# A change to a kernel

A Trainium2 kernel in raw Bass. Each change is traced through the code before it is run; then its result is given, and at the end why.

## The kernel

This version passes the check below. Parts that the changes do not touch are left out, as marked.

~~~python
import math
from contextlib import ExitStack
import concourse.bass as bass
from concourse import mybir
ALU = mybir.AluOpType
ACT = mybir.ActivationFunctionType
AX = mybir.AxisListType
F32 = mybir.dt.float32
F16 = mybir.dt.float16
I32 = mybir.dt.int32
U8 = mybir.dt.uint8
BF16 = mybir.dt.bfloat16
ds = bass.ds
P = 128
EPS = 1e-5
PAD_DST = 30000
FAR = 20000.0
NEVER = 4.0e6
def build(nc, x, src, dst, rel, w_rel_t, b_rel_col, b_rel_row, w_ih_t, b_ih_col, b_hh_col, w1_t, b1_col, w2_t, b2_col,
          w3_t, b3_row, wr_row, br_one, f1, f1_col, f2, f2_row, out):
    N, D = x.shape
    E = src.shape[0]
    H = f1.shape[1]
    KC = D // P
    HC = H // P
    NB = -(-N // P)
    SIZES = (4, 4, 4, 4, 4, 3, 2)
    NS = len(SIZES)
    LAST = N - (NB - 1) * P
    TE = -(-E // P)
    TC = -(-(TE + 4) // P)
    TW = TC * P
    RQ = 8
    NSEL = max(1, int(0.5 * N)) - 1
    W = 2 * D
    HOT = 6
    A = 2 * NB
    CENTER = NB * P // 2
    OR = 6
    RR = 4
    KR, MORE_KEYS = 9, 7
    KEYS_ON = KR + MORE_KEYS
    NK = 8
    WIDE = 10
    GRAIN = 32
    KEYS = WIDE * A
    SLOT_PRICE = 0.09
    BITS = 4
    CAND = 1 << BITS
    ROUNDS = 32 // BITS
    SHARE = 5
    SCALE = 64.0
    AB = 8
    GT = 2
    PASSES = -(-TE // GT)
# ... lines 56 to 58 left out
    def blocks(s):
        return SIZES[s]
    def start_of(s):
        return sum(SIZES[:s])
    def super_of(b):
        return max(s for s in range(NS) if start_of(s) <= b)
    def reach(n, far=4.0):
        if n >= N:
            return TE, TE
        p = math.sqrt(n / N)
        middle, dev = E * p / P, far * math.sqrt(E * p * (1 - p)) / P
        return max(0, math.floor(middle - dev)), min(TE, math.ceil(middle + dev))
    def first_tile(b):
        return reach(b * P)[0]
    def end_tile(b):
        return reach((b + 1) * P)[1]
    TH = 4 * round(end_tile(HOT - 1) / 4)
    COLD = first_tile(HOT)
    NQ = -(-(TE - COLD) // 4)
    FIRST_BURSTS, LATER_BURST = 14, 7
    PAUSES = [4 * i for i in range(1, FIRST_BURSTS + 1)]
# ... lines 80 to 84 left out
        def moved(n, sign):
            d = n * P / E
            return max(0.0, d + sign * 3.3 * math.sqrt(d * (1 - d) / E))
# ... lines 88 to 90 left out
        before = N * (high ** 2 - max(0.0, high - moved(-i, 1)) ** 2)
# ... lines 92 to 114 left out
    def slots_of(nodes):
        return max(b for _, b in nodes) - min(a for a, _ in nodes)
    def widened(made):
        spare = NK * P - sum(slots_of(nodes) for _, _, nodes in made)
        assert spare >= 0
        while spare:
            before = spare
            for _, _, nodes in made:
                a, b = nodes[-1]
                if spare and b - a < WIDE and b == max(z for _, z in nodes) and slots_of(nodes) < P:
                    nodes[-1] = (a, b + 1)
                    spare -= 1
            assert spare < before
        return made
# ... lines 129 to 143 left out
    WINS = riffled(widened(windows()))
    NWIN = len(WINS)
    SLOT0 = [sum(slots_of(nodes) for _, _, nodes in WINS[:j]) for j in range(NWIN)]
    TILES = []
    for j, (t, c, nodes) in enumerate(WINS):
        base = SLOT0[j] - min(a for a, _ in nodes)
        TILES += [(t + i, base + a, base + b) for i, (a, b) in enumerate(nodes)]
    OFFSET = {t + i: a for t, _, nodes in WINS for i, (a, _) in enumerate(nodes)}
    WIDTH = {t: hi - lo for t, lo, hi in TILES}
# ... lines 153 to 166 left out
    PARTS = [part for j in range(NWIN) for part in cut(j)]
    HALVES = [[(p, max(lo, x), min(hi, y)) for p, (lo, hi) in enumerate(PARTS) if x < hi and y > lo] for _, x, y in TILES]
    FIRST_IN = [min(n for n in range(TH) if any(o == p for o, _, _ in HALVES[n])) for p in range(len(PARTS))]
    LAST_IN = [max(n for n in range(TH) if any(o == p for o, _, _ in HALVES[n])) for p in range(len(PARTS))]
    DONE = [max(LAST_IN[:p + 1]) for p in range(len(PARTS))]
    assert FIRST_IN == sorted(FIRST_IN) and all(DONE[p - 4] < FIRST_IN[p] for p in range(4, len(PARTS)))
    TICKS = [n for n in range(TH) if n % 4 == 3 or n in DONE]
    def ticked(n):
        return min(i for i, o in enumerate(TICKS) if o >= n) + 1
    def bank_wait(p):
        n = FIRST_IN[p]
        return n - 1 if n % 2 == 0 and n and (p < 4 or DONE[p - 4] < n - 1) else n
    def last_part(k):
        return max(p for p in range(len(PARTS)) if PARTS[p][0] < (k + 1) * P)
    REACH = [reach(n) for n in range(N + 1)]
    def spans():
        made, t = [], COLD
        for s in range(NS):
            end = REACH[min(N, (start_of(s) + blocks(s)) * P)][1]
            while t < end:
                base = max(HOT * P, min(n for n in range(N) if t < REACH[n + 1][1]))
                z = max(z for z in range(t + 1, end + 1) if max(n for n in range(N) if z - 1 >= REACH[n][0]) < base + P)
                if 0 < end - z < 5:
                    z = t + (end - t + 1) // 2
                made.append((base, t, z))
                t = z
        return made
    GW = spans()
    NG = len(GW)
    def span_of(t):
        return max(w for w in range(NG) if t >= GW[w][1])
    def own(w):
        return (GW[w + 1][0] if w + 1 < NG else N) - GW[w][0]
    def first_super(w):
        return super_of(GW[w][0] // P)
    def last_super(w):
        return super_of(min(NB - 1, (GW[w][0] + P - 1) // P))
    def spans_in(s):
        return [w for w in range(NG) if first_super(w) <= s <= last_super(w)]
    assert all(0 < own(w) <= P for w in range(NG)) and GW[0][0] == HOT * P and GW[-1][0] + P >= N
    def lowest(t):
        if t < TH:
            return GRAIN * min(b for b in range(HOT * P // GRAIN) if t < reach((b + 1) * GRAIN)[1] or (b + 1) * GRAIN == HOT * P)
        return GW[span_of(t)][0] if t < TE else 0
    def highest_hot(t):
        return GRAIN * (max(b for b in range(HOT * P // GRAIN) if t >= reach(b * GRAIN)[0]) + 1)
    def highest(t):
        if t < COLD:
            return highest_hot(t)
        return GW[span_of(t)][0] + P if t < GW[-1][1] else 2 * PAD_DST
    def segments(f, n):
        made = []
        for t in range(n):
            if made and made[-1][2] == f(t):
                made[-1][1] = t + 1
            else:
                made.append([t, t + 1, f(t)])
        return made
    LOWS = segments(lowest, TW)
    HIGHS = segments(highest, TW)
    OFFSETS = segments(lambda t: OFFSET[t], TH)
    WIDTHS = segments(lambda t: WIDTH[t], TH)
    N_CONSTS = 14
    N_BOUNDS = len(LOWS) + len(HIGHS) + len(OFFSETS) + len(WIDTHS)
    NH = super_of(HOT - 1) + 1
    def nodes_in(s, k):
        first, end = start_of(s) * P, min(start_of(s) + blocks(s), HOT) * P
        runs = [(lowest(t), highest_hot(t)) for t, x, y in TILES if x < (k + 1) * P and y > k * P]
        runs += [(k * P, (k + 1) * P)] if k < HOT else []
        made = []
        for lo, hi in sorted((max(first, lo), min(end, hi)) for lo, hi in runs):
            if lo < hi and made and lo <= made[-1][1]:
                made[-1] = (made[-1][0], max(hi, made[-1][1]))
            elif lo < hi:
                made.append((lo, hi))
        return made
    CHOSEN = [(s, k, lo, hi) for s in range(NH) for k in range(NK) for lo, hi in nodes_in(s, k)]
    SHORT = min([4] + [k for s, k, _, _ in CHOSEN if s])
    assert start_of(1) * P <= 512 and HOT <= start_of(2)
    CHUNKS = sorted((q, w) for w, (_, t, z) in enumerate(GW) for q in range((t - COLD) // 4, (z - 1 - COLD) // 4 + 1))
    FIRST_OF = {w: min(c for c, (_, o) in enumerate(CHUNKS) if o == w) for w in range(NG)}
    LAST_OF = {w: max(c for c, (_, o) in enumerate(CHUNKS) if o == w) for w in range(NG)}
    assert all(FIRST_OF[w] < LAST_OF[w] for w in range(NG))
    DONE_WITH = [max(c for c, (o, _) in enumerate(CHUNKS) if o == q) for q in range(NQ)]
    def tiles_of(c):
        q, w = CHUNKS[c]
        return (max(0, GW[w][1] - COLD - 4 * q), min(4, GW[w][2] - COLD - 4 * q))
    def quad_tiles(q):
        return min(4, TE - COLD - 4 * q)
    def landed_at(q):
        return sum(16 * quad_tiles(k) for k in range(q % RQ, q + 1, RQ))
    TURNS = PASSES * (HOT + NG) + 1
    def general_of(step):
        kind, i = step
        if kind == "hot":
            return i * P, P, i * 6 // (HOT + NG)
        return GW[i][0], own(i), (HOT + i) * 6 // (HOT + NG)
    HOMES = AB + 4 + NK - SHORT
    def free_behind(w):
        if w < AB + 4:
            return None
        if w < HOMES:
            return ("aggT", 1)
        return ("aggT", last_super(w - HOMES))
    with ExitStack() as ctx:
        def sb(name, shape, dt=F32):
            return ctx.enter_context(nc.sbuf_tensor(name, shape, dt))
        def sem(name):
            return ctx.enter_context(nc.semaphore(name))
        table = nc.dram_tensor("message_table", [2 * NB * P, W], F16).ap()
        X = sb("X", [P, NB, D])
        late = sb("late", [P, NB * D + 6 * 512 + HC * 512])
        Y = late[:, 0:NB * D].rearrange("p (t d) -> p t d", d=D)
        G = late[:, NB * D:NB * D + 6 * 512].rearrange("p (g n) -> p g n", g=6)
        big = late[:, NB * D + 6 * 512:NB * D + (6 + HC) * 512]
        T = late[:, 0:A * D].bitcast(F16).rearrange("p (a w) -> p a w", a=A)
        def both(t):
            return T.rearrange("p (r t) w -> p r t w", r=2)[:, :, t, :]
        assert A * D <= NB * D + (6 + HC) * 512
        half_a = sb("half_a", [P, KC * 3 * D + KC * H])
        WI = half_a[:, 0:KC * 3 * D].rearrange("p (c n) -> p c n", c=KC)
# ... lines 288 to 295 left out
        def n2T(s):
            return aggT if s == NS - 1 else fT
        def hidden_of(s):
            n = blocks(s) * P
            return G.rearrange("p g n -> p (g n)")[:, 0:HC * n].rearrange("p (c n) -> p c n", c=HC) if s == NS - 1 else hT
        def counts(k):
            half = half_a if k % 2 == 0 else half_b
            return half[:, 0:P * A // 2].bitcast(F16).rearrange("p (n a) -> p n a", a=A)
# ... lines 304 to 306 left out
        slot_row = half_a[:, 2 * TW + TH:2 * TW + TH + NK * P]
# ... lines 308 to 312 left out
        def pv(n, v=prep):
            return v[:, n * TW:(n + 1) * TW]
        src_i, dst_i, rel_i = pv(0, raw_i), pv(1, raw_i), pv(2, raw_i)
        dst_f, row_f = pv(3), pv(4)
        tmin_b = pv(5)
# ... lines 318 to 327 left out
        keyT = lists[:, TW:TW + TH]
# ... lines 329 to 333 left out
        def key_slot(t):
            i = t % KEYS_ON
            return oh_key[:, i * 512:(i + 1) * 512] if i < KR else spare_keys[i - KR]
# ... lines 337 to 340 left out
        iota16 = sb("iota16", [P, 512], F16)
# ... lines 342 to 344 left out
        WR = sb("WR", [P, 2, KC, D])
        more_sums = sb("more_sums", [P, NK - SHORT, D])
        def slot_sums(k):
            if k < SHORT:
                return fT[:, :, :].rearrange("p c n -> p (c n)")[:, k * D:(k + 1) * D]
            return more_sums[:, k - SHORT, :]
# ... lines 351 to 354 left out
        def agg(w):
            return sums_of[w % HOMES]
        chosen, used = {}, [0, 0]
        for i, (s, k, lo, hi) in enumerate(CHOSEN):
            home = (oh_key, oh_row)[s]
            chosen[i] = home[:, used[s]:used[s] + 2 * (hi - lo)].bitcast(F32)
            used[s] += 2 * (hi - lo)
        assert used[0] <= KR * 512 and used[1] <= RR * 4 * P
        def feat(t):
            return agg_ring[:, t % AB, :]
        bias_row = onehot[:, 0:4 * D].bitcast(F32)
        iota = sb("iota", [P, P])
        W1 = sb("W1", [P, KC, P])
        W2 = sb("W2", [P, P])
        W3 = sb("W3", [P, D])
        br_col = sb("br_col", [P, 4])
        bi = sb("bi", [P, 6])
        bh = sb("bh", [P, 6])
        bg = sb("bg", [P, 6])
        b1 = sb("b1", [P, 1])
        b2 = sb("b2", [P, 1])
# ... lines 376 to 380 left out
        ident = sb("ident", [P, P])
        ones = sb("ones", [P, P])
        pcol = sb("pcol", [P, 1])
        ones16 = sb("ones16", [P, P], F16)
        zeros16 = sb("zeros16", [P, P], F16)
        earlier = sb("earlier", [P, P], F16)
        st = sb("st", [P, 4, 6])
        mv = sb("mv", [P, NB, 2])
        ve = sb("ve", [P, NB])
        sd = sb("sd", [P, NB])
        rs = sb("rs", [P, NB])
        wcol = sb("wcol", [P, NB])
        tmm = sb("tmm", [P, 2, TC])
        slot_node = sb("slot_node", [P, NK])
        slot_own = sb("slot_own", [P, NK])
        bad = sb("bad", [P, 1])
        away = sb("away", [P, 3])
        plan = sb("plan", [1, 1], I32)
        g_rows = sb("g_rows", [P, GT, W], F16)
        g_hot = sb("g_hot", [P, GT, P], F16)
        pause_out = sb("pause_out", [P, 12, 4])
        g_index = sb("g_index", [P, GT], I32)
        mw = sb("mw", [P, NB])
        digits = sb("digits", [P, CAND], I32)
        digits_f = sb("digits_f", [P, ROUNDS, CAND])
        base = sb("base", [P, CAND], I32)
        shifted = sb("shifted", [P, ROUNDS, CAND], I32)
        flip = sb("flip", [P, CAND], I32)
        cand = sb("cand", [P, CAND], I32)
        cand_f = cand[:, :].bitcast(F32)
        tally = sb("tally", [P, CAND])
        digit = sb("digit", [P, 1], I32)
        found = sb("found", [P, 1], I32)
        found_f = found[:, :].bitcast(F32)
        sign = sb("sign", [P, 2], I32)
        pad_low = sb("pad_low", [P, 1])
        above = sb("above", [P, NB])
        n_above = sb("n_above", [P, 1])
        room = sb("room", [P, 1])
        equal = sb("equal", [P, NB], F16)
        shifts = [sb(f"shifts{i}", [P, 32 + NB]) for i in range(2)]
        equal_before = sb("equal_before", [P, NB], F16)
        AG = [ctx.enter_context(nc.psum_tensor(f"AG{i}", [P, 512], F32)) for i in range(2)]
        BIG = [ctx.enter_context(nc.psum_tensor(f"BIG{i}", [P, 512], F32)) for i in range(4)]
        SM = [ctx.enter_context(nc.psum_tensor(f"SM{i}", [P, 512], F32)) for i in range(2)]
        x_in = [sem(f"x_in{i}") for i in range(NS)]
        first_in = [sem(f"first_in{i}") for i in range(SIZES[0])]
        rel_in = sem("rel_in")
        summed = sem("summed")
        lows_done = sem("lows_done")
        edges_in = sem("edges_in")
# ... lines 432 to 435 left out
        consts = sem("consts")
        bounds_set = sem("bounds_set")
        ident_ready = sem("ident_ready")
# ... lines 439 to 444 left out
        sm_full = sem("sm_full")
# ... lines 446 to 478 left out
        big_items, sm_items, at = [], [], {}
        L2_BANKS = [SM[0], SM[1], AG[0], AG[1]]
        L2_ITEMS = NB
        def note(kind, key):
            lst = big_items if kind == "big" else sm_items
            at[(kind,) + key] = len(lst)
            lst.append(key)
        def down_parts(s):
            cuts = (0, 2, 4, 6, HC) if s < NS - 2 else (0, 3, 6, HC)
            return [range(a, z) for a, z in zip(cuts, cuts[1:])]
        steps_of = []
        PIECES = 25
        def piece(i):
            return range(A * i // PIECES, A * (i + 1) // PIECES)
        def bundles():
            fixed = []
            def downs(s, *js):
                return [("down", (s, j, h)) for j in js if s >= 0 and j < blocks(s) for h in range(len(down_parts(s)))]
            def hidden(s, lo, hi):
                return [("F1", (s, c)) for c in range(lo, hi)]
            def quarters(s, j, *pieces):
                return [("down", (s, j, h)) for h in pieces if s >= 0]
# ... lines 501 to 521 left out
        POINTS = {}
# ... lines 523 to 540 left out
        def chosen_time(s):
            return sum(hi - lo for o, _, lo, hi in CHOSEN if o == s) * KC * 4 / 2400
# ... lines 543 to 549 left out
            def land(q):
                while len(landed) <= q:
                    k = len(landed)
                    begin = max(landed[-1] if landed else 120.5, waited[k - RQ] + 3.0 if k >= RQ else 0.0)
                    landed.append(begin + 1.25 * quad_tiles(k) + (3.0 if k in PAUSES else 0.0))
                return landed[q]
# ... lines 556 to 588 left out
            def do(kind, s):
                nonlocal now
                starts.append(now)
                steps_of.append((kind, s))
                now += took(kind, s)
                ends[(kind, s)] = now
# ... lines 595 to 608 left out
            def blocked():
                w = CHUNKS[c][1]
                return LAST_OF[w] == c and free_behind(w) is not None and free_behind(w) not in ends
# ... lines 612 to 634 left out
        def other_orders():
            place = {step: i for i, step in enumerate(steps_of)}
            vector, scalar = [], []
            def ahead(i, lead, after=None):
                at_time = starts[i] - lead
                if after is not None:
                    at_time = max(at_time, starts[place[after] + 1])
                return at_time
            def late(end, *needed):
                return max(end, min([end + 8.0] + [starts[place[step]] - 4.0 for step in needed if step]))
            for t in range(TH):
                wait_at = place[("tile", t - t % 2)]
                vector.append((ahead(wait_at, 8.0, ("tile", t - KEYS_ON) if t >= KEYS_ON else None), 1, ("key", t)))
                if t % 4 == 0:
                    q = t // 4
                    i = place[("tile", max(0, t - 1))]
                    free = ("tile", 4 * (q - RR) + 3) if q >= RR else None
                    vector.append((ahead(i, 6.0, free), 0, ("rows", q)))
            for n in range(len(CHUNKS)):
                i = place[("chunk", max(0, n - 1))]
                vector.append((ahead(i, 5.0, ("chunk", n - OR) if n >= OR else None), 2, ("mask", n)))
            for i, (kind, s) in enumerate(steps_of):
# ... lines 657 to 700 left out
            def turn(s):
                for c in range(KC):
                    note("big", ("featT", s, c))
# ... lines 704 to 741 left out
        def share(s):
            return 1 if s == NS - 1 else 2
        def pairs(s):
            return -(-blocks(s) // 2)
        def pair(s, q):
            return min(2, blocks(s) - 2 * q)
        LISTS_AT, SLOTS_AT = 1, 2
        BIASES = {2: (0, 1), 4: (2, 3), 5: (4, 5, 6)}
# ... lines 750 to 754 left out
        for n, key in enumerate(big_items):
# ... lines 756 to 758 left out
        def _(sp):
            def load_x(s):
                lo, hi = start_of(s), min(start_of(s) + blocks(s), NB - 1)
                if hi > lo:
                    sp.dma_start(X[:, lo:hi, :], x[lo * P:hi * P, :].rearrange("(t p) d -> p t d", p=P)).then_inc(x_in[s], 16)
                if start_of(s) + blocks(s) == NB:
                    sp.wait_ge(pads_set, 1)
                    sp.dma_start(X[0:LAST, NB - 1, :], x[(NB - 1) * P:N, :]).then_inc(x_in[s], 16)
            for t in range(blocks(0)):
                sp.dma_start(X[:, t, :], x[t * P:(t + 1) * P, :]).then_inc(first_in[t], 16)
            load_x(1)
            full = E // P
            wide = full // P
            sp.wait_ge(pads_set, 4)
            for a, t in ((src, src_i), (dst, dst_i), (rel, rel_i)):
                t3 = t.rearrange("p (c e) -> p c e", c=TC)
                sp.dma_start(t3[:, 0:wide, :], a[0:wide * P * P].rearrange("(c p e) -> p c e", p=P, e=P)).then_inc(edges_in, 16)
                if full > wide * P:
                    sp.dma_start(t3[0:full - wide * P, wide, :],
# ... lines 778 to 788 left out
            for t, a in loads:
                sp.dma_start(t, a).then_inc(weights_in, 16)
            for s in range(NS):
                n = blocks(s)
                for r in range(2):
                    k = 2 * s + r
                    sp.wait_ge(lows_done, at[("sm", "L2", s, n - 1)] + 1)
                    row = (r * NB + start_of(s)) * P
                    sp.dma_start(table[row:row + n * P, :].rearrange("(t p) w -> p t w", p=P),
                                 T[:, r * NB + start_of(s):r * NB + start_of(s) + n, :]).then_inc(stored[k % 2], 16)
            sp.wait_ge(sm_full, at[("sm", "dense", NK - 2)] + 1)
            sp.dma_start(WI, w_ih_t.rearrange("(c p) n -> p c n", p=P)).then_inc(late_in[0], 16)
            sp.wait_ge(sm_full, at[("sm", "dense", NK - 1)] + 1)
            sp.dma_start(F1, f1.rearrange("(c p) n -> p c n", p=P)).then_inc(late_in[1], 16)
            sp.dma_start(F2, f2.rearrange("(c p) n -> p c n", p=P)).then_inc(late_in[2], 16)
            for n in range(NB):
                sp.wait_ge(out_ready, n + 1)
                if n < NB - 1:
                    sp.dma_start(out[n * P:(n + 1) * P, :], X[:, n, :]).then_inc(out_done, 16)
                else:
                    sp.dma_start(out[n * P:N, :], X[0:LAST, n, :]).then_inc(out_done, 16)
            sp.wait_ge(out_done, 16 * NB)
        @block.gpsimd
        def _(pool):
            nc.gpsimd.memset(X[:, NB - 1, :], 0.0).then_inc(pads_set, 1)
            nc.gpsimd.memset(src_i, 0).then_inc(pads_set, 1)
            nc.gpsimd.memset(rel_i, 0).then_inc(pads_set, 1)
            nc.gpsimd.memset(dst_i, PAD_DST).then_inc(pads_set, 1)
            nc.gpsimd.iota(iota[:, :], pattern=[[1, P]], base=0, channel_multiplier=0,
                           allow_small_or_imprecise_dtypes=True).then_inc(consts, 1)
            nc.gpsimd.iota(pcol[:, :], pattern=[[1, 1]], base=0, channel_multiplier=1,
                           allow_small_or_imprecise_dtypes=True).then_inc(consts, 1)
            nc.gpsimd.memset(ones[:, :], 1.0).then_inc(consts, 1)
            nc.gpsimd.iota(iota16[:, :], pattern=[[1, 512]], base=0, channel_multiplier=0,
                           allow_small_or_imprecise_dtypes=True).then_inc(consts, 1)
            for k in range(2):
                nc.gpsimd.iota(iota_b[:, k, :], pattern=[[1, P], [0, 4]], base=k * P - CENTER, channel_multiplier=0,
                               allow_small_or_imprecise_dtypes=True).then_inc(consts, 1)
            nc.gpsimd.iota(digits[:, :], pattern=[[1, CAND]], base=0, channel_multiplier=0).then_inc(consts, 1)
            nc.gpsimd.memset(flip[:, 0:CAND // 2], -1).then_inc(consts, 1)
            nc.gpsimd.memset(flip[:, CAND // 2:CAND], -2 ** 31).then_inc(consts, 1)
            for k in range(2):
                nc.gpsimd.memset(shifts[k][:, 0:32], 0.0).then_inc(consts, 1)
            nc.gpsimd.memset(ones16[:, :], 1.0).then_inc(consts, 1)
            nc.gpsimd.memset(zeros16[:, :], 0.0).then_inc(consts, 1)
            nc.gpsimd.iota(slot_own[:, :], pattern=[[P, NK]], base=0, channel_multiplier=1,
                           allow_small_or_imprecise_dtypes=True).then_inc(consts, 1)
            for t, made in ((low_t, LOWS), (high_t, HIGHS), (width_t, WIDTHS), (tile_low, OFFSETS)):
                for lo, hi, v in made:
                    nc.gpsimd.memset(t[:, lo:hi], float(v)).then_inc(bounds_set, 1)
            pool.wait_ge(plan_ready, 1)
            more = pool.value_load(plan[0:1, 0:1], min_val=0, max_val=PASSES)
# ... lines 841 to 882 left out
        def _(act):
            for t, a in ((WR[:, :, :, :], w_rel_t.rearrange("r (c p) n -> p r c n", p=P)), (br_col[:, :], b_rel_col),
                         (bias_row, b_rel_row.broadcast_to([P, 2 * D]))):
                act.dma_start(t, a).then_inc(rel_in, 16)
            def big(*key):
                n = at[("big",) + key]
                act.wait_ge(big_full, full_at[("big",) + key])
                return BIG[n % 4]
            def roots(n, lo, hi):
                act.wait_ge(var_ready, n)
                nc.scalar.activation(sd[:, lo:hi], ve[:, lo:hi], ACT.Sqrt).then_inc(std_ready, 1)
            def turn(s):
                for c in range(KC):
                    b = big("featT", s, c)
                    n = blocks(s) * P
                    nc.scalar.activation(fT[:, c, 0:n], b[:, 0:n], ACT.Copy).then_inc(big_free, 1)
# ... lines 899 to 903 left out
            for s in range(NS):
# ... lines 905 to 932 left out
                if s == SLOTS_AT:
                    b = big("slots")
                    nc.scalar.activation(slot_node[:, :], b[:, 0:NK], ACT.Copy).then_inc(big_free, 1)
            def evict(p):
                lo, hi = PARTS[p]
                for r in (lo // P, (hi - 1) // P):
                    if r >= 2 and (lo <= r * P < hi):
                        act.wait_ge(sm_full, at[("sm", "dense", r - 2)] + 1)
                act.wait_ge(counted, ticked(DONE[p]))
                b = BIG[at[("big", "window", p)] % 4]
                mid = min(hi, (lo // P + 1) * P)
# ... lines 944 to 989 left out
        def _(pe):
            def big(*key):
                n = at[("big",) + key]
                if n >= 4:
                    pe.wait_ge(big_free, n - 3)
                return BIG[n % 4]
            def sm(*key):
                n = at[("sm",) + key]
                if n < L2_ITEMS:
                    if n >= 4:
                        pe.wait_ge(summed, n - 3)
                    return L2_BANKS[n % 4]
                if n >= L2_ITEMS + 2:
                    pe.wait_ge(sm_free, n - L2_ITEMS - 1)
                return SM[n % 2]
            def read(*key):
                pe.wait_ge(big_free, at[("big",) + key] + 1)
            def turn(name, s, tile):
                for c in range(KC):
                    b = big(name, s, c)
                    for j in range(blocks(s)):
                        last = nc.tensor.transpose(b[:, j * P:(j + 1) * P], tile(j)[:, c * P:(c + 1) * P], ident[:, :])
                    last.then_inc(big_full, 1)
            def feat_turn(s):
                if s == 0:
                    pe.wait_ge(ident_ready, 1)
                pe.wait_ge(feat_ready, s + 1)
                turn("featT", s, lambda j: feat(start_of(s) + j))
# ... lines 1018 to 1063 left out
            def linear(bank, n, weight, data, depth):
                for k in range(depth):
                    last = nc.tensor.matmul(bank[:, 0:n], weight(k), data(k), start=(k == 0), stop=(k == depth - 1))
                last.then_inc(big_full, 1)
            def phase(kind, s):
# ... lines 1069 to 1102 left out
                elif kind == "W3":
                    read("W2", s)
                    for q in range(pairs(s)):
                        b = sm("W3", s, q)
                        for j in range(pair(s, q)):
                            t = 2 * q + j
                            last = nc.tensor.matmul(b[:, j * D:(j + 1) * D], aggT[:, 1, t * P:(t + 1) * P], W3[:, :],
                                                    start=True, stop=True)
                        last.then_inc(sm_full, 1)
                elif kind == "n2T":
                    pe.wait_ge(n2_ready, s + 1)
                    turn("n2T", s, lambda j: n2[:, j, :])
            def hidden(s, c):
                if s == 0 and c == 0:
                    pe.wait_ge(late_in[1], 16)
                if c == 0:
                    read("n2T", s, KC - 1)
                n = blocks(s) * P
                linear(big("F1", s, c), n, lambda k: F1[:, k, c * P:(c + 1) * P], lambda k: n2T(s)[:, k, 0:n], KC)
            def down(s, j, h):
# ... lines 1123 to 1133 left out
                if h == len(down_parts(s)) - 1 and (j % k == k - 1 or j == blocks(s) - 1):
                    last.then_inc(sm_full, 1)
            def pick(r):
                pe.wait_ge(cand_ready, r + 1)
                w = SHARE * CAND
                for i in range(NB // SHARE):
                    last = nc.tensor.matmul(AG[1][:, 0:w], ones16[:, :], at_least[:, i * w:(i + 1) * w],
                                            start=(i == 0), stop=(i == NB // SHARE - 1))
                last.then_inc(cand_counted, 1)
            def ties():
                pe.wait_ge(cand_ready, ROUNDS + 1)
                nc.tensor.matmul(AG[1][:, 0:1], ones[:, :], n_above[:, :], start=True, stop=True)
                nc.tensor.matmul(AG[1][:, 64:64 + NB], earlier[:, :], equal[:, :], start=True, stop=False)
                nc.tensor.matmul(AG[1][:, 64:64 + NB], ones16[:, :], equal_before[:, :], start=False,
                                 stop=True).then_inc(cand_counted, 1)
            pe.wait_ge(lows_done, L2_ITEMS)
            pe.wait_ge(weights_in, 16 * N_LOADS)
# ... lines 1151 to 1173 left out
            def count(n):
# ... lines 1175 to 1182 left out
                if due:
                    pe.wait_ge(big_free, at[("big", "window", due[-1])] - 3)
                rows = oh_row[:, (n // 4 % RR) * 4 * P:(n // 4 % RR + 1) * 4 * P].rearrange("p (n t) -> p n t", t=4)
                for p, lo, hi in HALVES[n]:
# ... lines 1187 to 1190 left out
                if n in TICKS:
                    mm.then_inc(counted, 1)
            def dense(k, i):
                if i == 0:
                    read("window", last_part(k))
                    sm("dense", k)
                bank = SM[at[("sm", "dense", k)] % 2]
                for a in piece(i):
                    mm = nc.tensor.matmul(bank[:, :], counts(k)[:, :, a], T[:, a, :], start=(a == 0), stop=(a == A - 1),
                                          skip_group_check=True)
                if i == PIECES - 1:
                    mm.then_inc(sm_full, 1)
            def visit(c):
                q, w = CHUNKS[c]
# ... lines 1205 to 1240 left out
        def _(dve):
            steps = [0]
            def step(ins):
                steps[0] += 1
                ins.then_inc(v_step, 1)
                dve.wait_ge(v_step, steps[0])
            def sm(*key):
                n = at[("sm",) + key]
                dve.wait_ge(sm_full, n + 1)
                return SM[n % 2]
            dve.wait_ge(consts, 2)
            nc.vector.tensor_scalar(ident[:, :], iota[:, :], pcol[:, :], None, ALU.is_equal).then_inc(ident_ready, 1)
            def constants():
                dve.wait_ge(consts, N_CONSTS)
                nc.vector.tensor_scalar(earlier[:, :], iota[:, :], pcol[:, :], None, ALU.is_gt)
                for r in range(ROUNDS):
                    last = nc.vector.tensor_scalar(shifted[:, r, :], digits[:, :], 32 - BITS - BITS * r, None, ALU.logical_shift_left)
                step(last)
                nc.vector.tensor_copy(digits_f[:, 0, :], digits[:, :])
                nc.vector.tensor_copy(digits_f[:, 1:ROUNDS, :], shifted[:, 1:ROUNDS, :])
                step(nc.vector.tensor_tensor(cand[:, :], shifted[:, 0, :], flip[:, :], ALU.bitwise_xor))
                nc.vector.memset(cand[:, 0:1], 0)
                nc.vector.tensor_scalar(pad_low[:, :], pcol[:, :], float(LAST), -3e38, ALU.is_ge, ALU.mult)
            def ln(s):
# ... lines 1265 to 1281 left out
            def edge_lists():
# ... lines 1283 to 1288 left out
                dve.wait_ge(lists_ready, 1)
                dve.wait_ge(consts, N_CONSTS)
                for m in range(2):
                    for c in range(TC):
# ... lines 1293 to 1295 left out
            def add_bias(i):
                dve.wait_ge(sm_full, i + 1)
                nc.vector.tensor_tensor(sums[:, i % 4, :], L2_BANKS[i % 4][:, :], bias_row, ALU.add).then_inc(summed, 1)
            def low(i):
                dve.wait_ge(hi_ready, i + 1)
                t = both(i)
                nc.vector.scalar_tensor_tensor(t[:, :, D:W], sums[:, i % 4, :].rearrange("p (r d) -> p r d", r=2), 0.0,
                                               t[:, :, 0:D], ALU.max, ALU.subtract).then_inc(lows_done, 1)
            def lows(s):
                i, n = start_of(s), blocks(s)
                for j in range(n):
                    add_bias(i + j)
                    if j:
                        low(i + j - 1)
                low(i + n - 1)
            def make_windows():
                dve.wait_ge(bounds_set, N_BOUNDS)
                dve.wait_ge(big_free, at[("big", "spread", 3)] + 1)
                for j, (t, c, nodes) in enumerate(WINS):
                    first, k, m = min(a for a, _ in nodes), slots_of(nodes), len(nodes)
                    nc.vector.tensor_scalar(slot_row[:, SLOT0[j]:SLOT0[j] + k], iota[:, 0:k], tmin_b[:, c:c + 1], float(first),
                                            ALU.add, ALU.add)
                    last = nc.vector.tensor_scalar(tile_low[:, t:t + m], tile_low[:, t:t + m], tmin_b[:, c:c + 1], None, ALU.add)
                step(last)
                dve.sem_inc(slots_ready, 1)
                far = tmp[:, 0:TH]
                nc.vector.tensor_tensor(low_t[:, 0:TH], low_t[:, 0:TH], tile_low, ALU.max)
                step(nc.vector.scalar_tensor_tensor(far, tmax_b[:, 0:TH], float(HOT * P - 1), tile_low, ALU.min, ALU.subtract))
                nc.vector.tensor_tensor(far, far, width_t, ALU.is_ge)
                nc.vector.tensor_tensor(tmin_b, tmin_b, low_t, ALU.is_lt)
# ... lines 1326 to 1346 left out
            def biases(*supers):
                if supers[0] == 0:
                    dve.wait_ge(weights_in, 16 * N_LOADS)
                    nc.vector.tensor_tensor(bg[:, :], bi[:, :], bh[:, :], ALU.add).then_inc(bias_ready, 1)
                for s in supers:
                    t, n = start_of(s), blocks(s)
                    nc.vector.tensor_tensor(X[:, t:t + n, :], X[:, t:t + n, :],
                                            b3[:, :].unsqueeze(1).broadcast_to([P, n, D]), ALU.add)
# ... lines 1355 to 1371 left out
            def residual(s):
                for q in range(pairs(s)):
                    b = sm("W3", s, q)
                    k, a = pair(s, q), start_of(s) + 2 * q
                    step(nc.vector.tensor_tensor(X[:, a:a + k, :], X[:, a:a + k, :],
                                                 b[:, 0:k * D].rearrange("p (t d) -> p t d", d=D), ALU.add))
                    dve.sem_inc(sm_free, 1)
# ... lines 1379 to 1393 left out
            def weigh(s):
# ... lines 1395 to 1397 left out
                for j in range(nb):
                    nc.vector.tensor_tensor_reduce(out=junk[:, j * D:(j + 1) * D], in0=n2[:, j, :], in1=wr[:, :], scale=1.0,
                                                   scalar=0.0, op0=ALU.mult, op1=ALU.add,
                                                   accum_out=wcol[:, t0 + j:t0 + j + 1]).then_inc(v_step, 1)
                steps[0] += nb
                dve.wait_ge(v_step, steps[0])
# ... lines 1404 to 1408 left out
            def gates(s):
                n = blocks(s) * P
                dve.wait_ge(big_free, at[("big", "gate", s, 3)] + 1)
                nc.vector.tensor_tensor(G[:, 0:2, 0:n], G[:, 0:2, 0:n], G[:, 2:4, 0:n], ALU.mult).then_inc(c_ready, 1)
                dve.wait_ge(tc_ready, s + 1)
                dve.wait_ge(big_free, at[("big", "gate", s, 5)] + 1)
                nc.vector.tensor_tensor(hnT[:, :, 0:n], G[:, 4:6, 0:n], G[:, 2:4, 0:n], ALU.mult).then_inc(hn_ready, 1)
            def add(s, q):
                b = sm("F2", s, q)
                a = start_of(s) + share(s) * q
                k = min(share(s), start_of(s) + blocks(s) - a)
                nc.vector.tensor_tensor(Y[:, a:a + k, :], b[:, 0:k * D].rearrange("p (t d) -> p t d", d=D),
                                        fb2[:, :].unsqueeze(1).broadcast_to([P, k, D]), ALU.add).then_inc(sm_free, 1)
            def mark_candidates():
                nc.vector.tensor_tensor(at_least.rearrange("p (t k) -> p t k", k=CAND),
                                        wcol[:, :].unsqueeze(2).broadcast_to([P, NB, CAND]),
                                        cand_f.unsqueeze(1).broadcast_to([P, NB, CAND]), ALU.is_ge).then_inc(cand_ready, 1)
            def pick(r):
                dve.wait_ge(cand_counted, r + 1)
# ... lines 1428 to 1449 left out
            def ties():
# ... lines 1451 to 1453 left out
                for i, d in enumerate((1, 2, 4, 8, 16)):
                    a, z = shifts[i % 2], shifts[(i + 1) % 2]
                    step(nc.vector.tensor_tensor(z[:, 32:32 + NB], a[:, 32:32 + NB], a[:, 32 - d:32 - d + NB], ALU.add))
                nc.vector.tensor_copy(equal_before[:, :], shifts[1][:, 31:31 + NB]).then_inc(cand_ready, 1)
                add(NS - 2, 0)
                dve.wait_ge(cand_counted, ROUNDS + 1)
# ... lines 1460 to 1467 left out
            def general(point):
                first, n, _ = general_of(point)
                with dve.If(more > 0):
                    dve.reg_mov(column, 0)
                    with dve.Fori(0, more):
                        dve.wait_ge(g_used, dve.snap(turn_at, min_val=1, max_val=TURNS))
                        dve.sem_inc(g_seen, 1)
                        target = dstT[:, ds(dve.snap(column, min_val=0, max_val=TW - GT), GT)]
                        if n < P:
                            nc.vector.memset(g_hot[:, :, n:P], 0.0)
                        for i in range(GT):
                            last = nc.vector.tensor_scalar(g_hot[:, i, 0:n], iota[:, 0:n], target[:, i:i + 1], float(-first),
                                                           ALU.subtract, ALU.is_equal)
                        last.then_inc(g_masks, 1)
                        dve.reg_add(turn_at, turn_at, 1)
                        dve.reg_add(column, column, GT)
            def key(n):
                t, lo, hi = TILES[n]
                if n == 0:
                    dve.wait_ge(lows_done, NB)
                if n >= KEYS_ON:
                    dve.wait_ge(counted, ticked(n - KEYS_ON))
                made = nc.vector.tensor_scalar(key_slot(n)[:, 0:(hi - lo) * A], iota16[:, 0:(hi - lo) * A], keyT[:, t:t + 1],
                                               None, ALU.is_equal)
                if n % 2 or n == TH - 1:
                    made.then_inc(keys_made, 1)
            def rows(q):
                if q >= RR:
                    dve.wait_ge(counted, ticked(4 * (q - RR) + 3))
                t, to = TILES[4 * q][0], (q % RR) * 4 * P
                nc.vector.tensor_tensor(oh_row[:, to:to + 4 * P].rearrange("p (n t) -> p n t", t=4),
                                        row16[:, t:t + 4].unsqueeze(1).broadcast_to([P, P, 4]),
                                        iota16[:, 0:4 * P].rearrange("p (n t) -> p n t", t=4), ALU.is_equal).then_inc(rows_made, 1)
            def dense_sum(k):
                bank = sm("dense", k)
                step(nc.vector.tensor_copy(slot_sums(k), bank[:, 0:D]))
                nc.vector.tensor_tensor(slot_sums(k), bank[:, D:W], slot_sums(k), ALU.add).then_inc(sm_free, 1)
            def choose():
                dve.wait_ge(counted, ticked(TH - 1))
                step(nc.vector.tensor_tensor(slot_node[:, :], slot_node[:, :], slot_own[:, :], ALU.subtract))
                step(nc.vector.scalar_tensor_tensor(slot_node[:, :], slot_node[:, :], away[:, 2:3], slot_own[:, :], ALU.mult,
                                                    ALU.add))
                for i, (s, k, lo, hi) in enumerate(CHOSEN):
                    first = start_of(s) * P
                    last = nc.vector.tensor_scalar(chosen[i], iota16[:, lo - first:hi - first], slot_node[:, k:k + 1],
                                                   float(-first), ALU.subtract, ALU.is_equal)
                last.then_inc(chosen_ready, 1)
            moved = [0]
            def mask(c):
                q, w = CHUNKS[c]
                lo, hi = tiles_of(c)
                if c == FIRST_OF[w]:
                    if w >= 2:
                        dve.wait_ge(oh_ready, LAST_OF[w - 2] + 1)
                    nc.vector.tensor_scalar(iota_b[:, w % 2, :], iota_b[:, w % 2, :],
                                            float(GW[w][0] - (GW[w - 2][0] if w >= 2 else w * P)), None, ALU.add).then_inc(nodes_ready, 1)
                    moved[0] += 1
                    dve.wait_ge(nodes_ready, moved[0])
# ... lines 1526 to 1528 left out
                nc.vector.tensor_tensor(onehot[:, (c % OR) * 4 * P:(c % OR + 1) * 4 * P].rearrange("p (n t) -> p n t", t=4)[:, :, lo:hi],
                                        dst16[:, t + lo:t + hi].unsqueeze(1).broadcast_to([P, P, hi - lo]),
                                        iota_b[:, w % 2, :].rearrange("p (n t) -> p n t", t=4)[:, :, lo:hi],
                                        ALU.is_equal).then_inc(oh_ready, 1)
            def close(w):
                dve.wait_ge(visited, LAST_OF[w] + 1)
                if free_behind(w) is not None:
                    dve.wait_ge(big_full, full_at[("big",) + free_behind(w) + (KC - 1,)])
                nc.vector.tensor_reduce(agg(w), AG[w % 2][:, :].rearrange("p (h d) -> p d h", h=2), AX.X,
                                        ALU.add).then_inc(agg_done, 1)
# ... lines 1539 to 1568 left out
            for t in range(NB):
                if t + 1 in last_adds:
                    add(*last_adds[t + 1])
                if t in last_adds:
                    dve.wait_ge(sm_free, at[("sm", "F2") + last_adds[t]] + 1 - L2_ITEMS)
                nc.vector.scalar_tensor_tensor(X[:, t, :], Y[:, t, :], mw[:, t:t + 1], X[:, t, :], ALU.mult,
                                               ALU.add).then_inc(out_ready, 1)
N_LOADS = 12
N_REL_LOADS = 3
N_EDGE_LOADS = 9
def kernel(**inputs):
# ... lines 1580 to 1583 left out
    D = a["x"].shape[1]
    def gates(w):
        return np.concatenate([w[0:D], w[2 * D:3 * D], w[3 * D:4 * D]])
    def cols(v):
        return v.reshape(-1, P).T
# ... lines 1589 to 1603 left out
    for name, v in laid.items():
        v = np.ascontiguousarray(v)
        arrays[f"in_{name}"] = v
        args.append(nc.dram_tensor(f"in_{name}", v.shape, mybir.dt.from_np(v.dtype), kind="ExternalInput").ap())
    args.append(nc.dram_tensor("out", a["x"].shape, F32, kind="ExternalOutput").ap())
# ... lines 1609 to 1612 left out
~~~

## The check

Each version is built for the chip and then run in the instruction-level simulator with its race detector on. The run must end, and the outputs must be finite and agree with the reference within bounds. A version can fail by a data race, a semaphore race, a deadlock, NaN or inf, wrong values, a read of memory that it has not written, or a refusal by the build. The simulator fills memory that was never written with NaN and refuses most reads of bytes that still belong to an earlier tile.

## Change 1, to the kernel above

~~~diff
--- before.py
+++ after.py
@@ -33,14 +33,14 @@
     RQ = 8
     NSEL = max(1, int(0.5 * N)) - 1
     W = 2 * D
-    HOT = 6
+    HOT = 7
     A = 2 * NB
     CENTER = NB * P // 2
     OR = 6
     RR = 4
-    KR, MORE_KEYS = 9, 7
+    KR, MORE_KEYS = 8, 7
     KEYS_ON = KR + MORE_KEYS
-    NK = 8
+    NK = 9
     WIDE = 10
     GRAIN = 32
     KEYS = WIDE * A
@@ -226,7 +226,7 @@
     HIGHS = segments(highest, TW)
     OFFSETS = segments(lambda t: OFFSET[t], TH)
     WIDTHS = segments(lambda t: WIDTH[t], TH)
-    N_CONSTS = 14
+    N_CONSTS = 13
     N_BOUNDS = len(LOWS) + len(HIGHS) + len(OFFSETS) + len(WIDTHS)
     NH = super_of(HOT - 1) + 1
     def nodes_in(s, k):
@@ -363,7 +363,6 @@
         def feat(t):
             return agg_ring[:, t % AB, :]
         bias_row = onehot[:, 0:4 * D].bitcast(F32)
-        iota = sb("iota", [P, P])
         W1 = sb("W1", [P, KC, P])
         W2 = sb("W2", [P, P])
         W3 = sb("W3", [P, D])
@@ -389,7 +388,7 @@
         ve = sb("ve", [P, NB])
         sd = sb("sd", [P, NB])
         rs = sb("rs", [P, NB])
-        wcol = sb("wcol", [P, NB])
+        wcol, mw, above = [keyT[:, i * NB:(i + 1) * NB] for i in range(3)]
         tmm = sb("tmm", [P, 2, TC])
         slot_node = sb("slot_node", [P, NK])
         slot_own = sb("slot_own", [P, NK])
@@ -400,7 +399,6 @@
         g_hot = sb("g_hot", [P, GT, P], F16)
         pause_out = sb("pause_out", [P, 12, 4])
         g_index = sb("g_index", [P, GT], I32)
-        mw = sb("mw", [P, NB])
         digits = sb("digits", [P, CAND], I32)
         digits_f = sb("digits_f", [P, ROUNDS, CAND])
         base = sb("base", [P, CAND], I32)
@@ -408,18 +406,17 @@
         flip = sb("flip", [P, CAND], I32)
         cand = sb("cand", [P, CAND], I32)
         cand_f = cand[:, :].bitcast(F32)
-        tally = sb("tally", [P, CAND])
+        tally = keyT[:, 3 * NB:3 * NB + CAND]
         digit = sb("digit", [P, 1], I32)
         found = sb("found", [P, 1], I32)
         found_f = found[:, :].bitcast(F32)
         sign = sb("sign", [P, 2], I32)
         pad_low = sb("pad_low", [P, 1])
-        above = sb("above", [P, NB])
         n_above = sb("n_above", [P, 1])
         room = sb("room", [P, 1])
-        equal = sb("equal", [P, NB], F16)
+        equal = keyT[:, 4 * NB:5 * NB].bitcast(F16)[:, 0:NB]
         shifts = [sb(f"shifts{i}", [P, 32 + NB]) for i in range(2)]
-        equal_before = sb("equal_before", [P, NB], F16)
+        equal_before = keyT[:, 5 * NB:6 * NB].bitcast(F16)[:, 0:NB]
         AG = [ctx.enter_context(nc.psum_tensor(f"AG{i}", [P, 512], F32)) for i in range(2)]
         BIG = [ctx.enter_context(nc.psum_tensor(f"BIG{i}", [P, 512], F32)) for i in range(4)]
         SM = [ctx.enter_context(nc.psum_tensor(f"SM{i}", [P, 512], F32)) for i in range(2)]
@@ -644,7 +641,8 @@
                 return max(end, min([end + 8.0] + [starts[place[step]] - 4.0 for step in needed if step]))
             for t in range(TH):
                 wait_at = place[("tile", t - t % 2)]
-                vector.append((ahead(wait_at, 8.0, ("tile", t - KEYS_ON) if t >= KEYS_ON else None), 1, ("key", t)))
+                vector.append((ahead(wait_at, 8.0, ("tile", TICKS[ticked(t - KEYS_ON) - 1]) if t >= KEYS_ON else None), 1,
+                               ("key", t)))
                 if t % 4 == 0:
                     q = t // 4
                     i = place[("tile", max(0, t - 1))]
@@ -796,7 +794,7 @@
                     row = (r * NB + start_of(s)) * P
                     sp.dma_start(table[row:row + n * P, :].rearrange("(t p) w -> p t w", p=P),
                                  T[:, r * NB + start_of(s):r * NB + start_of(s) + n, :]).then_inc(stored[k % 2], 16)
-            sp.wait_ge(sm_full, at[("sm", "dense", NK - 2)] + 1)
+            sp.wait_ge(sm_full, at[("sm", "dense", (NK - 1) // 2 * 2)] + 1)
             sp.dma_start(WI, w_ih_t.rearrange("(c p) n -> p c n", p=P)).then_inc(late_in[0], 16)
             sp.wait_ge(sm_full, at[("sm", "dense", NK - 1)] + 1)
             sp.dma_start(F1, f1.rearrange("(c p) n -> p c n", p=P)).then_inc(late_in[1], 16)
@@ -814,13 +812,11 @@
             nc.gpsimd.memset(src_i, 0).then_inc(pads_set, 1)
             nc.gpsimd.memset(rel_i, 0).then_inc(pads_set, 1)
             nc.gpsimd.memset(dst_i, PAD_DST).then_inc(pads_set, 1)
-            nc.gpsimd.iota(iota[:, :], pattern=[[1, P]], base=0, channel_multiplier=0,
+            nc.gpsimd.iota(iota16[:, :], pattern=[[1, 512]], base=0, channel_multiplier=0,
                            allow_small_or_imprecise_dtypes=True).then_inc(consts, 1)
             nc.gpsimd.iota(pcol[:, :], pattern=[[1, 1]], base=0, channel_multiplier=1,
                            allow_small_or_imprecise_dtypes=True).then_inc(consts, 1)
             nc.gpsimd.memset(ones[:, :], 1.0).then_inc(consts, 1)
-            nc.gpsimd.iota(iota16[:, :], pattern=[[1, 512]], base=0, channel_multiplier=0,
-                           allow_small_or_imprecise_dtypes=True).then_inc(consts, 1)
             for k in range(2):
                 nc.gpsimd.iota(iota_b[:, k, :], pattern=[[1, P], [0, 4]], base=k * P - CENTER, channel_multiplier=0,
                                allow_small_or_imprecise_dtypes=True).then_inc(consts, 1)
@@ -1249,10 +1245,10 @@
                 dve.wait_ge(sm_full, n + 1)
                 return SM[n % 2]
             dve.wait_ge(consts, 2)
-            nc.vector.tensor_scalar(ident[:, :], iota[:, :], pcol[:, :], None, ALU.is_equal).then_inc(ident_ready, 1)
+            nc.vector.tensor_scalar(ident[:, :], iota16[:, 0:P], pcol[:, :], None, ALU.is_equal).then_inc(ident_ready, 1)
             def constants():
                 dve.wait_ge(consts, N_CONSTS)
-                nc.vector.tensor_scalar(earlier[:, :], iota[:, :], pcol[:, :], None, ALU.is_gt)
+                nc.vector.tensor_scalar(earlier[:, :], iota16[:, 0:P], pcol[:, :], None, ALU.is_gt)
                 for r in range(ROUNDS):
                     last = nc.vector.tensor_scalar(shifted[:, r, :], digits[:, :], 32 - BITS - BITS * r, None, ALU.logical_shift_left)
                 step(last)
@@ -1313,7 +1309,7 @@
                 dve.wait_ge(big_free, at[("big", "spread", 3)] + 1)
                 for j, (t, c, nodes) in enumerate(WINS):
                     first, k, m = min(a for a, _ in nodes), slots_of(nodes), len(nodes)
-                    nc.vector.tensor_scalar(slot_row[:, SLOT0[j]:SLOT0[j] + k], iota[:, 0:k], tmin_b[:, c:c + 1], float(first),
+                    nc.vector.tensor_scalar(slot_row[:, SLOT0[j]:SLOT0[j] + k], iota16[:, 0:k], tmin_b[:, c:c + 1], float(first),
                                             ALU.add, ALU.add)
                     last = nc.vector.tensor_scalar(tile_low[:, t:t + m], tile_low[:, t:t + m], tmin_b[:, c:c + 1], None, ALU.add)
                 step(last)
@@ -1476,7 +1472,7 @@
                         if n < P:
                             nc.vector.memset(g_hot[:, :, n:P], 0.0)
                         for i in range(GT):
-                            last = nc.vector.tensor_scalar(g_hot[:, i, 0:n], iota[:, 0:n], target[:, i:i + 1], float(-first),
+                            last = nc.vector.tensor_scalar(g_hot[:, i, 0:n], iota16[:, 0:n], target[:, i:i + 1], float(-first),
                                                            ALU.subtract, ALU.is_equal)
                         last.then_inc(g_masks, 1)
                         dve.reg_add(turn_at, turn_at, 1)
~~~

### Trace

Step 1. The diff in order.
- Constants: `HOT` 6 to 7, `KR` 9 to 8 (so `KEYS_ON` 16 to 15), `NK` 8 to 9. These resize `oh_key`, `more_sums`, `slot_node`, `slot_own`, `slot_row`, `CHOSEN`, `GW` and `CHUNKS`.
- `N_CONSTS` 14 to 13.
- The buffer `iota` [P,P] F32 is removed.
- `wcol`, `mw`, `above`, `tally`, `equal`, `equal_before` become columns of `keyT`.
- `other_orders`: the key's earliest time follows the tile that raises the tick.
- Sync queue: the `WI` load waits for dense `(NK - 1) // 2 * 2`.
- Pool: the `iota` instruction is gone and `iota16` moves to the front.
- Vector: `ident`, `earlier`, `slot_row` and `g_hot` read `iota16`.

Step 2. Count of `consts`. In the new Pool order: iota16 1, pcol 2, ones 3, iota_b 5, digits 6, flip 8, shifts 10, ones16 11, zeros16 12, slot_own 13. This equals `N_CONSTS` 13. The increments come on completion. The Vector wait `dve.wait_ge(consts, 2)` needs iota16 and pcol, the first two increments of `consts` in the Pool queue, and both are exactly what `ident` reads. The Trainium skill's GPSIMD page warns that Pool cores are not a barrier to each other, but an instruction completes only when all eight cores have, and these two are the first increments of this semaphore.

Step 3. Does fp16 change the values? `ident` and `earlier` use integers 0..127, exact. `make_windows` reads `iota16[:, 0:k]` with k at most P, by `slots_of(nodes) < P` before widening; the arithmetic is fp32 and the output `slot_row` is F32. `general` reads `iota16[:, 0:n]` with n at most 128 and compares in fp32. The scalars `pcol`, `tmin_b` and `target` keep their own dtype, which the engine converts. The operands are SBUF and legal. Every printed use of `iota` is replaced; left-out lines cannot be checked.

Step 4. Sizes. `SIZES` sums to 25, so NB = 25 and A = 50; W = 512 with D = 256. `keyT` has TH columns. The new columns are wcol 0:25, mw 25:50, above 50:75, tally 75:91, equal 100:125 and equal_before 125:150. None overlap. Is TH at least 150? E is not printed. The first bursts of `PAUSES` reach 56 quads after COLD, which suggests TE of several hundred (at least about 500). HOT*P/N = 896/3200 gives a root of 0.53, so TH would be near 268. Even a TE of 300 would give about 160. The columns fit on any plausible size. `bitcast(F16)[:, 0:NB]` starts at a 4-byte word and holds 50 halves, 25 used.

Step 5. Is `keyT` dead when `wcol` is first written? The printed reader is `key(n)` on Vector: `keyT[:, t:t + 1]`. The writer of `wcol` is `weigh(s)` on Vector, from `n2`, downstream of the aggregation. `choose()` waits `counted, ticked(TH - 1)`, meaning every hot tile was counted, so every key had been made and its keyT read completed. The norm of a super comes after `choose` through `chosen_ready`. So the write follows the last read by a completed chain. `dstT` for `general` is not in the changed columns so far as the name shows; the exact lines of `lists` and whether it aliases something later are left out.

Step 6. Are all bytes of the new names written first? `wcol` gets column t0+j for each of the 25 blocks over all partitions. `equal`, `above`, `tally` and `mw` are written in `ties` and `pick`, partly left out, and the removed buffers had no Pool memset in the printed list. Stale key values would be overwritten just as fresh memory had to be.

Step 7. The key ring. `key(n)` for n = 15 waits `counted >= ticked(0)`, the tick at tile 3 or an earlier DONE. Slot n % 15 = 0 was last read by tile 0: closed. For n = 16, ticked(1) covers tile 1. In a middle case, n = 100 reuses slot 10 of key 85, and waits for ticked(85), at most tile 87. The last n, TH-1, waits for at most tile TH-13. The PE at pair (n, n+1) needs key n+1, whose wait is at tile n+1-15+3 = n-11 or earlier: no cycle. `key_slot` uses i < 8 in `oh_key` and 8..14 in `spare_keys[0..6]`, seven entries, matching `MORE_KEYS`. The order hunk makes the planned time agree with that wait, so rows or masks are not placed behind it wrongly.

Step 8. Counts halves. `counts(k)` uses half_a for even k, so with NK = 9 the last user of half_a is dense 8. `(9-1)//2*2` = 8: the WI load into half_a waits for `at dense 8 + 1`. The old formula would give 7 and race; the new one closes it. F1 and F2 wait for dense 8, the last of all. For eviction, counts(8) waits for dense 6 through `r >= 2`.

Step 9. `slot_row` ends at 2*TW+TH+1152. With TW = 512 and TH about 268 that is 2444, against KC*3*D plus KC*H = at least 1536 + 2*H; H of 1024 gives 3584. It fits. What lies behind `slot_row` is left out.

Step 10. Banks. SM items are indexed by `at`, with `n % 2` used by both PE and Vector. Dense now has nine items, so later W3 and F2 parities flip on both sides alike. `sm_free` gets one increment per item in `dense_sum`, `residual` and `add`. `add` waits use `at - L2_ITEMS`, generic.

Step 11. Does a third hot block in super 1 break homes? `HOT <= start_of(2)` is 7 <= 8. Super 1 is the last to read hot sums, and `free_behind` gives ("aggT", 1) for homes in `more_sums`: consistent. `slot_sums(k)` for k < SHORT, at most 4, fits fT's 1024 floats. `agg` homes number AB+4+NK-SHORT; the list `sums_of` is left out.

Step 12. `mask`. GW[0][0] = 896. w = 0 adds 896 to base -1600; w = 1 adds GW[1][0]-128 to 128-1600. Values stay within 2048, exact in fp16. `choose` uses `iota16[:, lo-first:hi-first]`, at most 384 for super 1.

Step 13. The assertion `used[0] <= KR * 512 and used[1] <= RR * 4 * P`. The room is now 2048 floats for super 0 and 1024 for super 1. Super 1 has 384 own nodes from `(k * P, (k + 1) * P)` plus tile spans with the 4-sigma spread, taken here as four slot blocks of roughly 130 to 180 each. The estimate is near 1000. The exact total depends on left-out `windows` and `riffled`, so it cannot be formed. Likewise `spare >= 0` in `widened` for 1152 slots now serving about 17% more nodes with 12.5% more slots: undecidable from the printed lines.

Step 14. Space per partition. Removed are iota 512, wcol, mw and above 300, tally 64, equal pair 100 and oh_key 1024. Added in the printed lines are more_sums 1024 per extra slot plus 8. The net is a decrease unless SHORT drops.

Step 15. Weighing. No printed line gives a certain fault. The riskiest new access is the `wcol` write over `keyT`, closed by the `counted, ticked(TH - 1)` wait in `choose`. The remaining risks are the build assertions of Step 13 and the unseen extent and aliases of `lists`. The dependent edits (WI wait, consts, tick timing) are consistent with each other, so the forecast is a pass.

Verdict before the run: it passes the check (chance of passing: 75 in 100).

### Result

The version passed the check. It also gave the right result on a Trainium2 chip.

## Why change 1 passed

A near version produced NaN or inf:

~~~text
NonfiniteError: half_a has 246 nan elements, 1.50146484375%
~~~

From that version to this one:

~~~diff
--- before.py
+++ after.py
@@ -642,5 +642,6 @@
             for t in range(TH):
                 wait_at = place[("tile", t - t % 2)]
-                vector.append((ahead(wait_at, 8.0, ("tile", t - KEYS_ON) if t >= KEYS_ON else None), 1, ("key", t)))
+                vector.append((ahead(wait_at, 8.0, ("tile", TICKS[ticked(t - KEYS_ON) - 1]) if t >= KEYS_ON else None), 1,
+                               ("key", t)))
                 if t % 4 == 0:
                     q = t // 4
@@ -794,5 +795,5 @@
                     sp.dma_start(table[row:row + n * P, :].rearrange("(t p) w -> p t w", p=P),
                                  T[:, r * NB + start_of(s):r * NB + start_of(s) + n, :]).then_inc(stored[k % 2], 16)
-            sp.wait_ge(sm_full, at[("sm", "dense", NK - 2)] + 1)
+            sp.wait_ge(sm_full, at[("sm", "dense", (NK - 1) // 2 * 2)] + 1)
             sp.dma_start(WI, w_ih_t.rearrange("(c p) n -> p c n", p=P)).then_inc(late_in[0], 16)
             sp.wait_ge(sm_full, at[("sm", "dense", NK - 1)] + 1)
~~~

The change raises `NK` to 9, so the last slot block, `counts(8)`, lies in `half_a` because 8 is even. `WI` starts in `half_a` too. Its load must follow the last matmul that reads counts there. The passing version waits for `at[("sm", "dense", (NK - 1) // 2 * 2)] + 1`, which is dense 8.

The near version waits for `NK - 2` = dense 7, which reads `half_b`, so `WI` could land while dense 8 still read `half_a`. With `NK` = 8 both formulas gave 6, which protected the old kernel.

The message names only the buffer, so the reader is likely dense 8. Its size supports this: 246 / 0.0150146484375 = 16384 = 128 × 128, the shape of one `counts(k)[:, :, a]` operand. `WI` covers 1536 of the 3200 floats of counts, 48%. If the low halves of fp32 weights read as fp16 are near random, 1/32 of them are NaN, and 0.48/32 = 1.5%.

The deciding rule comes from the code: the load must wait on the last even `dense`. The skill's DMA page supports it, since a semaphore wait happens on the issuing sequencer before dispatch and nothing later holds the transfer back. The differing `("key", t)` timing line has no evident link to this message.

The trace in hindsight. Step 8 decided it: it found that `counts(8)` uses `half_a`, that the new formula gives 8 and that the old one gives 7. The `consts` recount of 13, the key ring waits, the 384 nodes of super 1 and the end of `slot_row` at 2444 for the assumed TH all hold.

Steps 4 and 9 rested on guesses for TE, TH and H. Steps 5, 6, 9, 11 and 13 touched left-out lines: the layout of `lists`, `weigh`, `pick`, `ties`, what lies behind `slot_row`, `sums_of`, `windows`. The pass settles the build assertions on `used` and `spare`, and that the shared `keyT` columns work on these inputs.

To carry over. When a block count changes parity and blocks alternate between two buffers, recompute which block is the last reader of each buffer, and check every load that reuses a buffer against that block rather than against a fixed offset from the end.
